# A change to a kernel

A Trainium2 kernel in raw Bass. Each change is traced through the code before it is run; then its result is given, and at the end why.

## The inputs

From the reference program:

~~~python
kernel_name = 'mk_prb_d1_jaxref_r8_c2b5ee'
~~~

The reference program's inputs, by name, type and shape:

~~~text
L0_attn_x: float32 [16, 256, 128]
L0_attn_Wq: float32 [128, 128]
L0_attn_bq: float32 [128]
L0_attn_Wk: float32 [128, 128]
L0_attn_bk: float32 [128]
L0_attn_Wv: float32 [128, 128]
L0_attn_bv: float32 [128]
L0_attn_Wq2: float32 [128, 128]
L0_attn_bq2: float32 [128]
L0_attn_Wk2: float32 [128, 128]
L0_attn_bk2: float32 [128]
L0_attn_Wv2: float32 [128, 128]
L0_attn_bv2: float32 [128]
L0_attn_Wo: float32 [128, 128]
L0_attn_bo: float32 [128]
L0_attn_gamma: float32 [128]
L0_attn_beta: float32 [128]
L0_ffn_wg: float32 [64, 128]
L0_ffn_shared_w1: float32 [768, 128]
L0_ffn_shared_w2: float32 [128, 384]
L0_ffn_expert_w1: float32 [64, 768, 128]
L0_ffn_expert_w2: float32 [64, 128, 384]
~~~

## The kernel

This version passes the check below. Parts that the changes do not touch are left out, as marked.

~~~python
import concourse.bass as bass
from concourse import mybir
from contextlib import ExitStack
def at_least(engine, semaphore, count):
    if count > 0:
        engine.wait_ge(semaphore, count)
def block_kernel(nc, x, weights_d, vectors_d, shared_w, expert_w, const_d, out):
    fp32, fp16, bf16, i32 = mybir.dt.float32, mybir.dt.float16, mybir.dt.bfloat16, mybir.dt.int32
    ALU, ACT, AX = mybir.AluOpType, mybir.ActivationFunctionType, mybir.AxisListType
    P = 128
    B, L, D = x.shape
    T = B * L
    NT = T // P
    TB = L // P
    E = expert_w.shape[0]
    M = 4
    NG = E // M
    CAP, TOPK = 160, 8
    REST = CAP - P
    FC = expert_w.shape[2] // P // 3
    ROW = D + E
    H, DH = 16, D // 16
    EPS_LN, EPS_ATT, EPS_QK = 1e-5, 1e-3, 1e-6
    LOW = -3.0e38
    RB = 4
    NR = NT // RB
    HALF = NT // 2
    EARLY = NT - NG
    assert NG == B and M * NT == P and P + REST == CAP and EARLY == 2 * NR
    ups = [('s', s) for s in range(EARLY)]
    for g in range(NG):
        ups += [('e', g, 0), ('e', g, 1), ('e', g, 2), ('s', EARLY + g), ('e', g, 3)]
    up_at = {u: n for n, u in enumerate(ups)}
    downs = [('s', s) for s in range(EARLY)]
    for g in range(NG + 1):
        downs += [('e', g - 1, 3)] * (g > 0)
        downs += [('e', g, 0), ('e', g, 1), ('e', g, 2), ('s', EARLY + g)] * (g < NG)
    down_at = {u: n for n, u in enumerate(downs)}
    x_uses = [('rows', r) for r in range(NR)] + [('before',), ('table', 0), ('table', 1), ('first', 0)]
    a_uses = [('counts', r) for r in range(NR)] + [('table', 0), ('table', 1)]
    q_uses = [('logits', r) for r in range(NR)]
    v_uses = [('fold',), ('fold bias',)]
    for g in range(NG):
        x_uses += [('pair', g)] + [('table', g + 2)] * (g + 2 < NG) + [('first', g + 1)] * (g + 1 < NG)
        a_uses += [('rest', g - 1), ('sum', g - 1)] * (g > 0) + [('same', g)] + [('table', g + 2)] * (g + 2 < NG)
        q_uses += [('qk', g), ('out', g), ('project', g)]
        v_uses += [('values', g), ('kq', g), ('out T', g)]
    a_uses += [('rest', NG - 1), ('sum', NG - 1)]
    x_at, a_at, q_at, v_at = ({u: n for n, u in enumerate(uses)} for uses in (x_uses, a_uses, q_uses, v_uses))
    scatters = [(0, 0), (0, 1)]
    for g in range(1, NG):
        scatters += [(g - 1, 2), (g - 1, 3), (g, 0), (g - 1, M), (g, 1)]
    scatters += [(NG - 1, 2), (NG - 1, 3), (NG - 1, M)]
    flip = scatters.index((NG - 1, 1))
    adds_to = {u: 1 if n > flip else (n + flip) % 2 for n, u in enumerate(scatters)}
    QUAD = 4
    ctx = ExitStack()
    with ctx:
        def sb(name, shape, dt=fp32):
            return ctx.enter_context(nc.sbuf_tensor(name, shape, dt))
        def sem(name):
            return ctx.enter_context(nc.semaphore(name))
        def dram(name, shape, dt=fp32):
            return nc.dram_tensor(name, shape, dt, kind="Internal").ap()
        xng = dram("xng", [T + P, ROW])
        cum_d = dram("cum_d", [E, NT, P], fp16)
        acc = [dram(f"acc{k}", [T + P, D]) for k in range(2)]
        cpack = sb("cpack", [P, const_d.shape[1]])
        k = 0
        def const(width):
            nonlocal k
            k += width
            return cpack[:, k - width:k]
        ident, upper_f, before_f = const(P), const(P), const(P)
        earlier, head = const(P), const(P)
# ... lines 76 to 81 left out
        before = sb("before", [P, P], fp16)
# ... lines 83 to 97 left out
        x_sb = sb("x_sb", [P, NT, D])
# ... lines 99 to 108 left out
        cumL = sb("cumL", [P, NG, P], fp16)
        cumR = sb("cumR", [P, NG, M, P], fp16)
# ... lines 111 to 113 left out
        ge, oh = sb("ge", [P, CAP], fp16), sb("oh", [P, CAP], fp16)
# ... lines 115 to 139 left out
        bank = [ctx.enter_context(nc.psum_tensor(f"bank{i}", [P, 512], fp32)) for i in range(8)]
        Y, X, A, AQ, AV = bank[3:8]
# ... lines 142 to 147 left out
        cumL_in, cumR_in = [sem(f"cumL_in{k}") for k in range(2)], [sem(f"cumR_in{k}") for k in range(2)]
# ... lines 149 to 152 left out
        acc_in = [[sem(f"acc_in{k}_{h}") for h in range(M)] for k in range(2)]
# ... lines 154 to 162 left out
        cnt_done, base_done, jb_done, hot_step, table_step, cnt_step, idx_ready = (sem(n) for n in
            ("cnt_done", "base_done", "jb_done", "hot_step", "table_step", "positions_counted", "idx_ready"))
        past_done = sem("past_done")
        small_done, v_ready = sem("small_copied"), sem("rest_tokens")
        x_full, x_done, a_full, a_done, q_full, q_done, v_full, v_done, y_full, y_done = (sem(n) for n in
            ("x_full", "x_done", "a_full", "a_done", "q_full", "q_done", "v_full", "v_done", "y_full", "y_done"))
# ... lines 169 to 173 left out
        y_stat, y_aggr, var2_ready, rstd2_ready, yg_ready, res_done = (sem(n) for n in
            ("y_stat", "y_aggr", "var2_ready", "rstd2_ready", "yg_ready", "res_done"))
        sum_done, fin_done = sem("sum_done"), sem("fin_done")
# ... lines 177 to 181 left out
        out_n = out[0:T, :].rearrange("(n p) d -> p n d", p=P)
        def tiles(r):
            return slice(RB * r, RB * r + RB)
        def h_view(n, which, width):
            return bank[(2 * n + 2 - which) % 3][:, 0:FC * width].rearrange("p (c n) -> p c n", c=FC)
        N_ACC = -(-((T + P) * D // P) // 1024)
        NA = NT // M
        def counts_r(eng, k, first, end):
            for m in range(M):
                src = cum_d.rearrange("(q m) j t -> m j q t", m=M)[m, first:end, :, :]
                eng.dma_start(cumR[32 * m + first:32 * m + end, :, m, :], src).then_inc(cumR_in[k], 16)
        def acc_back(k, r):
            h = RB * r // NA
            return ew[k][h][:, 0:NA * D].rearrange("p (n d) -> p n d", d=D)[:, RB * r - NA * h:RB * r - NA * h + RB, :]
        @block.sync
        def _(sp):
            def x_block(r):
                sp.dma_start(x_sb[:, tiles(r), :], xr[:, tiles(r), :]).then_inc(x_in[r], 16)
            def up_weights(g, m):
                sp.dma_start(ew[g % 2][m][:, 0:6 * P], expert_w[M * g + m, :, 0:6 * P]).then_inc(w_in[g % 2][m], 16)
            def down_weights(g, m):
                sp.dma_start(ew[g % 2][m][:, 6 * P:], expert_w[M * g + m, :, 6 * P:]).then_inc(wd_in[g % 2][m], 16)
# ... lines 204 to 221 left out
            def fill(part):
                i, k = part
                flat = acc[i].rearrange("(p r) d -> p (r d)", p=P)
                n = min(1024, flat.shape[1] - k)
                sp.dma_start(flat[:, k:k + n], (betas, zeros)[i][:, 0:n]).then_inc(acc_set[i], 16)
            def counts_l(k, first, end):
                for m in range(M):
                    src = cum_d.rearrange("(q m) j t -> m j q t", m=M)[m, first:end, :, :]
                    sp.dma_start(cumL[32 * m + first:32 * m + end, :, :], src).then_inc(cumL_in[k], 16)
            def cum_store(r):
                sp.wait_ge(a_done, a_at['counts', r] + 1)
                sp.dma_start(cum_d[:, tiles(r), :], cum[:, r % 4, :, :]).then_inc(cum_out[r], 16)
            def gates_store(h):
                sp.wait_ge(gw_ready, h + 1)
                n = slice(HALF * h, HALF * h + HALF)
                sp.dma_start(xng_g[:, n, :], lg[:, n, :]).then_inc(gw_out[h], 16)
            for r in range(NR):
                sp.wait_ge(xn_ready, RB * (r + 1))
                sp.dma_start(xng_x[:, tiles(r), :], xn[:, tiles(r), :]).then_inc(xn_out[r], 16)
                if r == 2:
                    sp.wait_ge(fill_set, 2)
# ... lines 243 to 264 left out
            for g in range(1, NG - 1):
# ... lines 266 to 268 left out
                up_weights(g + 1, 1)
                sp.wait_ge(a_full, a_at['rest', g - 1] + 1)
                down_weights(g + 1, 0)
                sp.wait_ge(h1_full, up_at['e', g, 2] + 1)
                up_weights(g + 1, 2)
                sp.wait_ge(y_full, down_at['e', g, 1] + 1)
                down_weights(g + 1, 1)
                sp.wait_ge(h1_full, up_at['s', EARLY + g] + 1)
                up_weights(g + 1, 3)
                sp.wait_ge(h1_full, up_at['e', g, 3] + 1)
# ... lines 279 to 281 left out
            def acc_load(k):
                sp.wait_ge(a_full, a_at['rest', NG - 2 + k] + 1)
                for g, m in [u for u in scatters if adds_to[u] == k][-M - 1:]:
                    sp.wait_ge(s_sc[m], 16 * (g + 1))
                for h in range(M):
                    n = slice(NA * h, NA * h + NA)
                    sp.dma_start(ew[k][h][:, 0:NA * D].rearrange("p (n d) -> p n d", d=D), acc_n[k][:, n, :]).then_inc(acc_in[k][h], 16)
            acc_load(0)
            acc_load(1)
            for r in range(0, NR, 2):
                sp.wait_ge(fin_done, r + 1)
                sp.dma_start(out_n[:, tiles(r), :], x_sb[:, tiles(r), :]).then_inc(out_sem, 16)
            sp.wait_ge(out_sem, 16 * NR)
        @block.gpsimd
        def _(pool):
            pool.memset(half[:, :], -0.5).then_inc(half_set, 1)
            pool.memset(zeros[:, :], 0.0).then_inc(fill_set, 1)
            def row_rstd(r):
                pool.wait_ge(var_ready, 2 * r + 2)
                if r == 0:
                    pool.wait_ge(half_set, 1)
                pool.tensor_tensor(rstd[:, tiles(r)], var[:, tiles(r)], half[:, 0:RB], ALU.pow).then_inc(rstd_ready, 1)
                pool.wait_ge(rstd_ready, r + 1)
                pool.tensor_tensor(nb[:, tiles(r)], negm[:, tiles(r)], rstd[:, tiles(r)], ALU.mult).then_inc(nb_ready, 1)
            def offset(r):
                pool.wait_ge(xn_out[r], 16)
                pool.wait_ge(x_full, x_at['rows', r] + 1)
                pool.tensor_tensor(xn[:, tiles(r), :], xn[:, tiles(r), :], bo_b.unsqueeze(1).to_broadcast([P, RB, D]), ALU.add).then_inc(xb_ready, 1)
            row_rstd(0)
            row_rstd(1)
# ... lines 312 to 332 left out
            def gates(h):
                n = slice(HALF * h, HALF * h + HALF)
                pool.wait_ge(ex_ready, h + 1)
                pool.wait_ge(wt_ready, h + 1)
                pool.tensor_tensor(lg[:, n, :], lg[:, n, :], wt[:, n].unsqueeze(2).to_broadcast([P, HALF, E]), ALU.mult).then_inc(gw_ready, 1)
# ... lines 338 to 353 left out
            def scatter(g, m):
# ... lines 355 to 367 left out
                pool.indirect_dma_start(out=acc[adds_to[g, m]],
                                        out_offset=bass.IndirectOffsetOnAxis(ap=idx, axis=0),
                                        in_=src, in_offset=None, compute_op=ALU.add).then_inc(s_sc[m], 16)
            def attention_rstd(k):
                n = slice(QUAD * TB * k, QUAD * TB * (k + 1))
                pool.wait_ge(var2_ready, QUAD * (k + 1))
                pool.tensor_tensor(rstd2[:, n], var2[:, n], half[:, 0:QUAD * TB], ALU.pow).then_inc(rstd2_ready, 1)
# ... lines 375 to 399 left out
        def _(act):
            def load_silu():
                act.activation(scrap[:, 0:1], half[:, 0:1], ACT.Silu)
            def load_exp():
                act.activation(scrap[:, 1:2], half[:, 0:1], ACT.Exp)
            def normalise(r):
                act.wait_ge(nb_ready, r + 1)
                for t in range(RB * r, RB * r + RB):
                    act.activation(xn[:, t, :], x_sb[:, t, :], ACT.Identity, scale=rstd[:, t:t + 1], bias=nb[:, t:t + 1]).then_inc(xn_ready, 1)
            def rows_copy(r):
                act.wait_ge(x_full, x_at['rows', r] + 1)
                act.activation(xT[:, r * RB * P:(r + 1) * RB * P], X[:, :], ACT.Copy).then_inc(x_done, 1)
            def logits_copy(r):
                act.wait_ge(q_full, q_at['logits', r] + 1)
                act.activation(lg[:, tiles(r), :].rearrange("p j e -> p (j e)"), AQ[:, 0:RB * E], ACT.Copy).then_inc(q_done, 1)
            def cum_copy(r):
                act.wait_ge(a_full, a_at['counts', r] + 1)
                if r > 3:
                    act.wait_ge(cum_out[r - 4], 16)
                act.activation(cum[:, r % 4, :, :].rearrange("e j t -> e (j t)"), A[0:E, :], ACT.Copy).then_inc(a_done, 1)
            def silu(unit):
                n = up_at[unit]
                width = P if unit[0] == 's' else CAP
                act.wait_ge(h2_full, n + 1)
                act.activation(si[:, n % 2, :, 0:width], h_view(n, 2, width), ACT.Silu).then_inc(si_done, 1)
            def exps(h):
                n = slice(HALF * h, HALF * h + HALF)
                act.wait_ge(topm_ready, h + 1)
                act.activation(topm[:, n, :], topm[:, n, :], ACT.Exp).then_inc(etop_ready, 1)
                act.wait_ge(lgm_ready, h + 1)
                act.activation(lg[:, n, :], lg[:, n, :], ACT.Exp).then_inc(ex_ready, 1)
# ... lines 431 to 450 left out
            def narrow_copy(q):
                act.wait_ge(x_full, x_at['table', q] + 1)
                at_least(act, idx_ready, q)
                act.activation(nar[:, :], X[:, 0:P + 2 * (M + 1)], ACT.Copy).then_inc(x_done, 1)
            def first_copy(g):
                p = g % 2
                act.wait_ge(x_full, x_at['first', g] + 1)
                if g > 1:
                    act.wait_ge(h1_full, up_at['e', g - 2, 3] + 1)
                act.activation(xe[:, p, 0:2, 0:P], X[:, P:3 * P].rearrange("p (m r) -> p m r", m=2), ACT.Copy).then_inc(xr_done, 1)
                act.activation(xe[:, p, :, P:CAP], X[:, 0:P].rearrange("p (m r) -> p m r", m=M), ACT.Copy).then_inc(x_done, 1)
            def pair_copy(g):
                act.wait_ge(x_full, x_at['pair', g] + 1)
                act.activation(xe[:, g % 2, 2:4, 0:P], X[:, 0:2 * P].rearrange("p (m r) -> p m r", m=2), ACT.Copy).then_inc(x_done, 1)
            def y_copy(g, m):
                act.wait_ge(y_full, down_at['e', g, m] + 1)
                at_least(act, s_sc[m], 16 * g)
                act.activation(ys[:, m, :], Y[:, 0:P], ACT.Copy,
                               scale=gath[:, g % 2, m, D + M * g + m:D + M * g + m + 1]).then_inc(y_done, 1)
            def rest_copy(g):
                act.wait_ge(wrest_done, g + 1)
                act.wait_ge(a_full, a_at['rest', g] + 1)
                act.activation(ys[:, M, :], A[:, 0:P], ACT.Copy, scale=wrest[:, g % 2:g % 2 + 1]).then_inc(a_done, 1)
            def sum_copy(g):
                act.wait_ge(a_full, a_at['sum', g] + 1)
                at_least(act, s_sc[M], 16 * g)
                act.activation(ys[:, M + 1, :], A[:, 0:P], ACT.Copy).then_inc(a_done, 1)
            def exp_of(a):
                act.wait_ge(q_done, q_at['qk', a] + 1)
                at_least(act, f_ready, a)
                act.activation(eu[:, :, :], u1[:, :, :], ACT.Exp, bias=cols[:, 7:8]).then_inc(eu_ready, 1)
            def values_copy(a):
                act.wait_ge(v_full, v_at['values', a] + 1)
                if a > 0:
                    act.wait_ge(q_full, q_at['out', a - 1] + 1)
                act.activation(vT[:, :], AV[:, 0:L], ACT.Identity, bias=bvc[:, 0:1]).then_inc(v_done, 1)
            def out_copy(a):
                act.wait_ge(v_full, v_at['out T', a] + 1)
                if a > 0:
                    act.wait_ge(q_full, q_at['project', a - 1] + 1)
                act.activation(oT_s[:, :], AV[:, 0:L], ACT.Copy).then_inc(v_done, 1)
            cum_copy(NR - 1)
            silu(('s', NR))
            load_exp()
            for h in range(2):
                exps(h)
            exp_of(0)
            load_silu()
            silu(('s', NR + 1))
            values_copy(0)
            narrow_copy(0)
            silu(('s', NR + 2))
            silu(('s', NR + 3))
            narrow_copy(1)
            out_copy(0)
            for s in range(NR + 4, NR + 6):
                silu(('s', s))
            first_copy(0)
            for s in range(NR + 6, EARLY):
                silu(('s', s))
            for g in range(NG):
                attend = g + 1 < B
                silu(('e', g, 0))
                if attend:
                    load_exp()
                if g > 0:
                    y_copy(g - 1, 3)
                if attend:
                    exp_of(g + 1)
                    load_silu()
                pair_copy(g)
                silu(('e', g, 1))
                if g > 0:
                    rest_copy(g - 1)
                if attend:
                    values_copy(g + 1)
                y_copy(g, 0)
                silu(('e', g, 2))
                if g > 0:
                    sum_copy(g - 1)
                y_copy(g, 1)
                silu(('s', EARLY + g))
                if g + 2 < NG:
                    narrow_copy(g + 2)
                silu(('e', g, 3))
                if attend:
                    out_copy(g + 1)
                y_copy(g, 2)
                if g + 1 < NG:
                    first_copy(g + 1)
            y_copy(NG - 1, 3)
            rest_copy(NG - 1)
            sum_copy(NG - 1)
            for r in range(1, NR, 2):
                act.wait_ge(fin_done, r + 1)
                act.dma_start(out_n[:, tiles(r), :], x_sb[:, tiles(r), :]).then_inc(out_sem, 16)
        @block.vector
        def _(dve):
            dve.memset(ones[:, :], 1.0).then_inc(ones_set, 1)
            def statistics(r):
                dve.wait_ge(x_in[r], 16)
                for t in range(RB * r, RB * r + RB):
                    dve.bn_stats(st[:, t, :], x_sb[:, t, :]).then_inc(stat_d, 1)
                dve.wait_ge(stat_d, RB * (r + 1))
                for t in range(RB * r, RB * r + RB):
                    dve.bn_aggr(mv[:, t, :], st[:, t, :]).then_inc(aggr_d, 1)
                dve.wait_ge(aggr_d, RB * (r + 1))
                dve.tensor_scalar(var[:, tiles(r)], mv[:, tiles(r), 1], EPS_LN, None, ALU.add).then_inc(var_ready, 1)
                dve.tensor_scalar(negm[:, tiles(r)], mv[:, tiles(r), 0], -1.0, None, ALU.mult).then_inc(var_ready, 1)
            def shared_mul(s):
                n = up_at['s', s]
                dve.wait_ge(si_done, n + 1)
                dve.wait_ge(h1_full, n + 1)
                if s > 1:
                    dve.wait_ge(y_full, down_at['s', s - 2] + 1)
                dve.tensor_tensor(acs[:, s % 2, :, :], si[:, n % 2, :, 0:P], h_view(n, 1, P), ALU.mult).then_inc(ac_done, 1)
            def expert_mul(g, m):
                n = up_at['e', g, m]
                dve.wait_ge(si_done, n + 1)
                dve.wait_ge(h1_full, n + 1)
                if g > 1:
                    dve.wait_ge(a_full, a_at['rest', g - 2] + 1)
                dve.tensor_tensor(ac[:, g % 2, m, :, :], si[:, n % 2, :, :], h_view(n, 1, CAP), ALU.mult).then_inc(ac_done, 1)
            def shared_add(s):
                dve.wait_ge(y_full, down_at['s', s] + 1)
                dve.wait_ge(xn_ready, s + 1)
                dve.tensor_tensor(x_sb[:, s, :], x_sb[:, s, :], Y[:, 0:P], ALU.add).then_inc(y_done, 1)
            def largest(r):
                dve.wait_ge(q_done, q_at['logits', r] + 1)
                for t in range(RB * r, RB * r + RB):
                    dve.max(top[:, t, :], lg[:, t, :]).then_inc(top_ready, 1)
            def chosen(r):
# ... lines 583 to 586 left out
                if r > 1:
                    dve.wait_ge(a_full, a_at['counts', r - 2] + 1)
                dve.tensor_scalar(mask[:, r % 2, :, :], left[:, :, :], LOW / 3, None, ALU.is_lt).then_inc(mask_ready, 1)
            def less_max(h):
                n = slice(HALF * h, HALF * h + HALF)
                dve.wait_ge(left_ready, HALF * (h + 1))
                dve.tensor_tensor(topm[:, n, :], top[:, n, :], top[:, n, 0:1].to_broadcast([P, HALF, TOPK]), ALU.subtract).then_inc(topm_ready, 1)
                dve.tensor_tensor(lg[:, n, :], lg[:, n, :], top[:, n, 0:1].to_broadcast([P, HALF, E]), ALU.subtract).then_inc(lgm_ready, 1)
            def weights_of(h):
                n = slice(HALF * h, HALF * h + HALF)
                dve.wait_ge(etop_ready, h + 1)
                dve.tensor_reduce(tsum[:, n], topm[:, n, :], AX.X, ALU.add).then_inc(tsum_ready, 1)
                dve.wait_ge(tsum_ready, h + 1)
                dve.reciprocal(wt[:, n], tsum[:, n]).then_inc(wt_ready, 1)
            def fold_bias():
                dve.wait_ge(v_full, v_at['fold bias',] + 1)
                dve.wait_ge(s_vec, 16)
                dve.scalar_tensor_tensor(bqk1[:, :], AV[:, 0:2 * D], 1.0, vpack[:, 0:2 * D], ALU.add, ALU.add).then_inc(fold_done, 1)
                dve.tensor_tensor(bvc[:, :], AV[:, 2 * D:2 * D + 1], bcol[:, 3:4], ALU.add).then_inc(v_done, 1)
            statistics(0)
            statistics(1)
            statistics(2)
            dve.memset(cumR[:, :, :, :], 0.0).then_inc(cumR_set, 1)
            for r in range(NR):
                largest(r)
# ... lines 612 to 616 left out
                if r == 1:
                    dve.wait_ge(s_const, 16)
                    dve.tensor_copy(jb[:, :, :, 0], jrow[:, :].unsqueeze(1).to_broadcast([P, NG, M + 1])).then_inc(jb_done, 1)
                    dve.tensor_scalar(past[:, :], cols[:, 5:6], 1.0, None, ALU.add).then_inc(past_done, 1)
                if r == 6:
                    less_max(0)
                    fold_bias()
            def tiles_before():
                for k in range(2):
                    dve.wait_ge(cumL_in[k], 16 * M)
                dve.tensor_copy(cnt_f[:, :], cumL[:, :, P - 1]).then_inc(cnt_done, 1)
                dve.wait_ge(x_full, x_at['before',] + 1)
                dve.tensor_copy(base[:, :], X[:, 0:NG]).then_inc(base_done, 1)
                dve.wait_ge(cnt_done, 1)
                dve.tensor_tensor(nxt[:, :], X[:, 0:NG], cnt_f[:, :], ALU.add).then_inc(x_done, 1)
            def tile_bases():
                dve.wait_ge(base_done, 1)
                dve.tensor_tensor(jb[:, :, 0:M, 1], base[:, :].unsqueeze(2).to_broadcast([P, NG, M]),
                                  block4[:, :].unsqueeze(1).to_broadcast([P, NG, M]), ALU.mult).then_inc(jb_done, 1)
                dve.tensor_copy(jb[:, :, M, 1], base[:, :]).then_inc(jb_done, 1)
            def table_hot(q):
# ... lines 638 to 643 left out
                dve.wait_ge(hot_step, 3 * q + 1)
                dve.scalar_tensor_tensor(oh[:, :], slot[:, :], nxt[:, q:q + 1], ge[:, :], ALU.is_lt, ALU.mult).then_inc(hot_step, 1)
                dve.wait_ge(hot_step, 3 * q + 2)
                dve.tensor_tensor(ohr[:, :, :], oh[:, P:CAP].unsqueeze(1).to_broadcast([P, M, REST]),
                                  block4[:, :].unsqueeze(2).to_broadcast([P, M, REST]), ALU.mult).then_inc(hot_step, 1)
            small = nar[:, P:P + 2 * (M + 1)].rearrange("p (k a) -> p k a", a=2)
            def table_compare(q):
                dve.wait_ge(x_done, x_at['table', q] + 1)
                dve.tensor_tensor(thr[:, :], cols[:, 0:M + 1], small[:, :, 1], ALU.subtract).then_inc(table_step, 1)
                dve.tensor_scalar(hit[:, :], small[:, :, 0], 0.0, None, ALU.is_gt).then_inc(table_step, 1)
                dve.wait_ge(a_full, a_at['table', q] + 1)
                dve.wait_ge(table_step, 4 * q + 1)
                dve.tensor_scalar(le[:, M, :], nar[:, 0:P], thr[:, M:M + 1], None, ALU.is_le, ALU.add, accum_out=cnt[:, M:M + 1]).then_inc(cnt_step, 1)
                for m in range(M):
                    last = dve.tensor_scalar(le[:, m, :], A[:, m * P:(m + 1) * P], thr[:, m:m + 1], None, ALU.is_le, ALU.add,
                                             accum_out=cnt[:, m:m + 1])
                    if m < M - 1:
                        last.then_inc(cnt_step, 1)
                last.then_inc(a_done, 1)
            def table_tokens(q):
                dve.wait_ge(a_done, a_at['table', q] + 1)
                dve.wait_ge(cnt_step, M * (q + 1))
                dve.scalar_tensor_tensor(tok[:, :], cnt[:, :], float(NT), small[:, :, 0], ALU.mult, ALU.add).then_inc(table_step, 1)
                dve.wait_ge(table_step, 4 * q + 3)
                if q == 0:
                    dve.wait_ge(past_done, 1)
                dve.scalar_tensor_tensor(tok[:, :], tok[:, :], past[:, 0:1], hit[:, :], ALU.subtract, ALU.mult).then_inc(table_step, 1)
                dve.wait_ge(table_step, 4 * q + 4)
                if q > 3:
                    for m in range(M):
                        dve.wait_ge(s_sc[m], 16 * (q - 3))
                dve.tensor_scalar(idx_g[:, q % 4, :], tok[:, :], cols[:, 5:6], None, ALU.add).then_inc(idx_ready, 1)
                dve.tensor_scalar(v_rest[:, q:q + 1], tok[:, M:M + 1], cols[:, 5:6], None, ALU.add).then_inc(v_ready, 1)
            def rest_gate(g):
                dve.wait_ge(g_in[g % 2][M], 16 * (g // 2) + 16)
                dve.tensor_tensor(wr_t[:, :], gath[:, g % 2, M, D + M * g:D + M * g + M], block4[:, :], ALU.mult).then_inc(wr_step, 1)
                dve.wait_ge(wr_step, g + 1)
                if g > 1:
                    dve.wait_ge(a_done, a_at['rest', g - 2] + 1)
                dve.tensor_reduce(wrest[:, g % 2:g % 2 + 1], wr_t[:, :], AX.X, ALU.add).then_inc(wrest_done, 1)
            def rest_repeat(g):
                if g == 0:
                    dve.wait_ge(ones_set, 1)
                else:
                    dve.wait_ge(a_full, a_at['same', g - 1] + 1)
                dve.wait_ge(v_ready, g + 1)
                dve.tensor_scalar(vrep[:, :], ones[:, :], v_rest[:, g:g + 1], None, ALU.mult).then_inc(vrep_ready, 1)
            def rest_same(g):
                dve.wait_ge(a_full, a_at['same', g] + 1)
                dve.tensor_scalar(eq[:, g % 2, :], A[:, 0:P], v_rest[:, g:g + 1], None, ALU.is_equal).then_inc(a_done, 1)
            def rest_first(g):
# ... lines 695 to 701 left out
                if g > 1:
                    dve.wait_ge(s_sc[M], 16 * (g - 1))
                dve.tensor_scalar(idx_r[:, g % 2:g % 2 + 1], vr[:, :], cols[:, 5:6], None, ALU.add).then_inc(idxr_ready, 1)
            def queries_keys(a):
                dve.wait_ge(q_full, q_at['qk', a] + 1)
                dve.wait_ge(fold_done, 1)
                at_least(dve, eu_ready, a)
                dve.tensor_tensor(u1[:, :, :], AQ[:, :].rearrange("p (j n) -> p j n", j=TB),
                                  bqk1[:, :].unsqueeze(1).to_broadcast([P, TB, 2 * D]), ALU.add).then_inc(q_done, 1)
            def features(a):
                dve.wait_ge(eu_ready, a + 1)
                if a > 0:
                    dve.wait_ge(v_full, v_at['kq', a - 1] + 1)
                dve.scalar_tensor_tensor(f[:, :, :].rearrange("p j n -> p (j n)"), eu[:, :, :].rearrange("p j n -> p (j n)"), 1.0,
                                         u1[:, :, :].rearrange("p j n -> p (j n)"), ALU.min, ALU.max).then_inc(f_ready, 1)
            def qk_product(a):
                dve.wait_ge(f_ready, a + 1)
                dve.tensor_tensor(qk[:, :, :], f[:, :, 0:D], f[:, :, D:2 * D], ALU.mult).then_inc(qk_ready, 1)
            def qk_sum(a):
                dve.wait_ge(qk_ready, a + 1)
                dve.tensor_reduce(qks[:, :, :], qk[:, :, :].rearrange("p j (h d) -> p j h d", h=H), AX.X, ALU.add).then_inc(qks_step, 1)
            def qk_inverse(a):
                dve.wait_ge(qks_step, 2 * a + 1)
                dve.tensor_scalar(qks[:, :, :], qks[:, :, :], EPS_QK, None, ALU.add).then_inc(qks_step, 1)
                dve.wait_ge(qks_step, 2 * a + 2)
                dve.reciprocal(rq[:, :, :], qks[:, :, :]).then_inc(rq_ready, 1)
            def heads(a):
                dve.wait_ge(v_full, v_at['kq', a] + 1)
                if a > 0:
                    dve.wait_ge(q_full, q_at['out', a - 1] + 1)
                dve.tensor_tensor(S_s[:, :], AV[:, 0:P], head[:, :], ALU.mult).then_inc(v_done, 1)
            def attention_scale(a):
                dve.wait_ge(q_full, q_at['out', a] + 1)
                dve.wait_ge(rq_ready, a + 1)
                if a > 0:
                    dve.wait_ge(v_full, v_at['out T', a - 1] + 1)
                dve.tensor_tensor(o_s[:, :, :].rearrange("p j (h d) -> p (j h) d", h=H),
                                  AQ[:, 0:TB * D].rearrange("p (n d) -> p n d", d=DH),
                                  rq[:, :, :].rearrange("p j h -> p (j h)").unsqueeze(2).to_broadcast([P, TB * H, DH]),
                                  ALU.mult).then_inc(q_done, 1)
            def attention_y(a):
                n = slice(TB * a, TB * a + TB)
                dve.wait_ge(q_full, q_at['project', a] + 1)
                dve.wait_ge(xb_ready, (TB * a + TB - 1) // RB + 1)
                dve.tensor_tensor(xn[:, n, :], AQ[:, 0:TB * D].rearrange("p (j n) -> p j n", j=TB), xn[:, n, :], ALU.add).then_inc(q_done, 1)
            def attention_stats(a):
                n = slice(TB * a, TB * a + TB)
                dve.wait_ge(q_done, q_at['project', a] + 1)
                for j in range(TB):
                    dve.bn_stats(st2[:, j, :], xn[:, TB * a + j, :]).then_inc(y_stat, 1)
                dve.wait_ge(y_stat, TB * (a + 1))
                for j in range(TB):
                    dve.bn_aggr(mv2[:, TB * a + j, :], st2[:, j, :]).then_inc(y_aggr, 1)
                dve.wait_ge(y_aggr, TB * (a + 1))
                dve.tensor_scalar(var2[:, n], mv2[:, n, 1], EPS_ATT, None, ALU.add).then_inc(var2_ready, 1)
            def finish(a):
                dve.wait_ge(rstd2_ready, a // QUAD + 1)
                at_least(dve, res_done, TB * a)
                for j in range(TB):
                    t = TB * a + j
                    dve.scalar_tensor_tensor(yg[:, j, :], xn[:, t, :], mv2[:, t, 0:1], gamma_b, ALU.subtract, ALU.mult).then_inc(yg_ready, 1)
                dve.wait_ge(yg_ready, TB * (a + 1))
                dve.wait_ge(y_done, down_at['s', TB * a + TB - 1] + 1)
                for j in range(TB):
                    t = TB * a + j
                    dve.scalar_tensor_tensor(x_sb[:, t, :], yg[:, j, :], rstd2[:, t:t + 1], x_sb[:, t, :], ALU.mult, ALU.add).then_inc(res_done, 1)
            less_max(1)
            shared_mul(NR)
            queries_keys(0)
            for h in range(2):
                weights_of(h)
            shared_add(NR)
            features(0)
            tiles_before()
            table_hot(0)
            tile_bases()
            shared_mul(NR + 1)
            qk_product(0)
            qk_sum(0)
            heads(0)
            table_compare(0)
            table_tokens(0)
            shared_mul(NR + 2)
            table_hot(1)
            shared_add(NR + 1)
            qk_inverse(0)
            attention_scale(0)
            shared_mul(NR + 3)
            shared_add(NR + 2)
            table_compare(1)
            table_tokens(1)
            shared_mul(NR + 4)
            shared_add(NR + 3)
            attention_y(0)
            shared_mul(NR + 5)
            shared_add(NR + 4)
            attention_stats(0)
            shared_add(NR + 5)
            shared_mul(NR + 6)
            shared_add(NR + 6)
            shared_mul(NR + 7)
            shared_add(NR + 7)
            for g in range(NG):
                a = g + 1
                rest_repeat(g)
                rest_gate(g)
                expert_mul(g, 0)
                if a < B:
                    queries_keys(a)
                if g + 2 < NG:
                    table_hot(g + 2)
                if a < B:
                    features(a)
                    qk_product(a)
                    qk_sum(a)
                expert_mul(g, 1)
                if g >= QUAD:
                    finish(g - QUAD)
                if a < B:
                    qk_inverse(a)
                expert_mul(g, 2)
                if a < B:
                    heads(a)
                rest_same(g)
                rest_first(g)
                if a == B:
                    finish(B - 4)
                shared_mul(EARLY + g)
                if a < B:
                    attention_scale(a)
                else:
                    finish(B - 3)
                if g + 2 < NG:
                    table_compare(g + 2)
                expert_mul(g, 3)
                if g + 2 < NG:
                    table_tokens(g + 2)
                if a < B:
                    attention_y(a)
                shared_add(EARLY + g)
                if a < B:
                    attention_stats(a)
            for a in range(B - 2, B):
                finish(a)
            dve.wait_ge(res_done, TB * B)
            for k, step in ((0, sum_done), (1, fin_done)):
                for r in range(NR):
                    if r % 2 == 0:
                        dve.wait_ge(acc_in[k][r // 2], 16)
                    if k == 1:
                        dve.wait_ge(sum_done, r + 1)
                    dve.tensor_tensor(x_sb[:, tiles(r), :], x_sb[:, tiles(r), :], acc_back(k, r), ALU.add).then_inc(step, 1)
        @block.tensor
        def _(pe):
            def rows_up(r):
                pe.wait_ge(xn_ready, RB * (r + 1))
                at_least(pe, x_done, x_at['rows', r])
                for j in range(RB):
                    last = pe.transpose(X[:, j * P:(j + 1) * P], xn[:, RB * r + j, :], ident)
                last.then_inc(x_full, 1)
            def logits(r):
                pe.wait_ge(x_done, x_at['rows', r] + 1)
                if r == 0:
                    pe.wait_ge(s_wg, 16)
                at_least(pe, q_done, q_at['logits', r])
                for j in range(RB):
                    t = RB * r + j
                    last = pe.matmul(AQ[:, j * E:(j + 1) * E], xT[:, t * P:(t + 1) * P], wg_s[:, :], start=True, stop=True)
                last.then_inc(q_full, 1)
            def counts(r):
                pe.wait_ge(mask_ready, r + 1)
                pe.wait_ge(cast_done, 3)
                at_least(pe, a_done, a_at['counts', r])
                for j in range(RB):
                    last = pe.matmul(A[0:E, j * P:(j + 1) * P], mask[:, r % 2, j, :], upper[:, :], start=True, stop=True)
                last.then_inc(a_full, 1)
            def fold_weights():
                pe.matmul(AV[:, 0:D], wqT_s, w2_s[:, 0, :], start=True, stop=True)
                pe.matmul(AV[:, D:2 * D], wkT_s, w2_s[:, 1, :], start=True, stop=True)
                pe.matmul(AV[:, 2 * D:3 * D], wvT_s, w2_s[:, 2, :], start=True, stop=True).then_inc(v_full, 1)
            def fold_bias():
                pe.wait_ge(brep_done, 2)
                pe.wait_ge(v_done, v_at['fold bias',])
                for k in range(2):
                    pe.matmul(AV[:, k * D:(k + 1) * D], brep[:, k, :], w2_s[:, k, :], start=True, stop=True)
                pe.matmul(AV[:, 2 * D:2 * D + 1], w2_s[:, 2, :], bcol[:, 2:3], start=True, stop=True).then_inc(v_full, 1)
            def shared_up(s):
                n = up_at['s', s]
                pe.wait_ge(x_done, x_at['rows', s // RB] + 1)
                for half_ in (1, 0):
                    if half_ == 1:
                        at_least(pe, ac_done, n - 1)
                    else:
                        at_least(pe, si_done, n)
                    for c in range(FC):
                        k = half_ * FC + c
                        last = pe.matmul(h_view(n, half_ + 1, P)[:, c, :], shw[:, k * P:(k + 1) * P], xT[:, s * P:(s + 1) * P],
                                         start=True, stop=True)
                    last.then_inc(h2_full if half_ else h1_full, 1)
            def shared_down(s):
                pe.wait_ge(ac_done, up_at['s', s] + 1)
                at_least(pe, y_done, down_at['s', s])
                for c in range(FC):
                    last = pe.matmul(Y[:, 0:P], acs[:, s % 2, c, :], shw[:, (2 * FC + c) * P:(2 * FC + c + 1) * P],
                                     start=(c == 0), stop=(c == FC - 1))
                last.then_inc(y_full, 1)
            def tiles_before():
                for k in range(2):
                    pe.wait_ge(cumL_in[k], 16 * M)
                pe.wait_ge(x_done, x_at['before',])
                pe.matmul(X[:, 0:NG], before[:, :], cumL[:, :, P - 1], start=True, stop=True).then_inc(x_full, 1)
            def table(q):
                pe.wait_ge(hot_step, 3 * q + 3)
                pe.wait_ge(a_done, a_at['table', q])
                if q == 0:
                    pe.wait_ge(jb_done, 3)
                    for k in range(2):
                        pe.wait_ge(cumR_in[k], 16 * M)
                pe.matmul(A[:, :], oh[:, 0:P], cumR[:, q, :, :].rearrange("p m t -> p (m t)"), start=True, stop=True).then_inc(a_full, 1)
                pe.wait_ge(x_done, x_at['table', q])
                pe.matmul(X[:, P:P + 8], oh[:, 0:P], jb[:, q, 0:M, :].rearrange("p m a -> p (m a)"), start=True, stop=True)
                pe.matmul(X[:, 0:P], ohr[:, :, :].rearrange("p m r -> p (m r)"), cumL[:, q, :], start=True, stop=True)
                pe.matmul(X[:, P + 8:P + 10], ohr[:, :, :].rearrange("p m r -> p (m r)"), jb[:, q, M, :], start=True, stop=True).then_inc(x_full, 1)
            def first_rows(g):
                p = g % 2
                pe.wait_ge(x_done, x_at['first', g])
                for k, m in enumerate((M, 0, 1)):
                    pe.wait_ge(g_in[p][m], 16 * (g // 2) + 16)
                    last = pe.transpose(X[:, k * P:(k + 1) * P], gath[:, p, m, 0:D], ident)
                last.then_inc(x_full, 1)
            def pair_rows(g):
                p = g % 2
                pe.wait_ge(x_done, x_at['pair', g])
                for k, m in enumerate((2, 3)):
                    pe.wait_ge(g_in[p][m], 16 * (g // 2) + 16)
                    last = pe.transpose(X[:, k * P:(k + 1) * P], gath[:, p, m, 0:D], ident)
                last.then_inc(x_full, 1)
            def up(g, m):
                p, n = g % 2, up_at['e', g, m]
                pe.wait_ge(x_done, (x_at['first', g] if m < 2 else x_at['pair', g]) + 1)
                if m < 2:
                    pe.wait_ge(xr_done, g + 1)
                pe.wait_ge(w_in[p][m], 16 * (g // 2) + 16)
                for half_ in (1, 0):
                    if half_ == 1:
                        pe.wait_ge(ac_done, n - 1)
                    else:
                        pe.wait_ge(si_done, n)
                    for c in range(FC):
                        k = half_ * FC + c
                        last = pe.matmul(h_view(n, half_ + 1, CAP)[:, c, :], ew[p][m][:, k * P:(k + 1) * P], xe[:, p, m, :],
                                         start=True, stop=True)
                    last.then_inc(h2_full if half_ else h1_full, 1)
            def down(g, m):
                pe.wait_ge(ac_done, up_at['e', g, m] + 1)
                pe.wait_ge(y_done, down_at['e', g, m])
                pe.wait_ge(wd_in[g % 2][m], 16 * (g // 2) + 16)
                for c in range(FC):
                    last = pe.matmul(Y[:, 0:P], ac[:, g % 2, m, c, 0:P], ew[g % 2][m][:, (6 + c) * P:(7 + c) * P],
                                     start=(c == 0), stop=(c == FC - 1))
                last.then_inc(y_full, 1)
            def down_rest(g):
                pe.wait_ge(a_done, a_at['rest', g])
                for c in range(FC):
                    for m in range(M):
                        last = pe.matmul(A[32 * m:32 * m + 32, 0:P], ac[:, g % 2, m, c, P:CAP], ew[g % 2][m][:, (6 + c) * P:(7 + c) * P],
                                         start=(c == 0), stop=(c == FC - 1))
                last.then_inc(a_full, 1)
            def rest_sum(g):
                pe.wait_ge(a_done, a_at['sum', g])
                pe.matmul(A[:, 0:P], eq[:, g % 2, :], ys[:, M, :], start=True, stop=True).then_inc(a_full, 1)
            def rest_turn(g):
                pe.wait_ge(vrep_ready, g + 1)
                pe.wait_ge(a_done, a_at['same', g])
                pe.transpose(A[:, 0:P], vrep[:, :], ident).then_inc(a_full, 1)
            def queries_keys(a):
                pe.wait_ge(q_done, q_at['qk', a])
                for j in range(TB):
                    t = TB * a + j
                    last = pe.matmul(AQ[:, j * 2 * D:(j + 1) * 2 * D], xT[:, t * P:(t + 1) * P], wqkv[:, 0:2 * D], start=True, stop=True)
                last.then_inc(q_full, 1)
            def values(a):
                pe.wait_ge(v_done, v_at['values', a])
                pe.matmul(AV[:, 0:L], wqkv[:, 2 * D:3 * D], xT[:, a * L:(a + 1) * L], start=True, stop=True).then_inc(v_full, 1)
            def keys_queries(a):
                pe.wait_ge(f_ready, a + 1)
                pe.wait_ge(v_done, v_at['kq', a])
                for j in range(TB):
                    last = pe.matmul(AV[:, 0:P], f[:, j, D:2 * D], f[:, j, 0:D], start=(j == 0), stop=(j == TB - 1))
                last.then_inc(v_full, 1)
            def attention_out(a):
                pe.wait_ge(v_done, v_at['kq', a] + 1)
                pe.wait_ge(q_done, q_at['out', a])
                for j in range(TB):
                    last = pe.matmul(AQ[:, j * D:(j + 1) * D], vT[:, j * P:(j + 1) * P], S_s[:, :], start=True, stop=True)
                last.then_inc(q_full, 1)
            def out_T(a):
                pe.wait_ge(q_done, q_at['out', a] + 1)
                pe.wait_ge(v_done, v_at['out T', a])
                for j in range(TB):
                    last = pe.transpose(AV[:, j * P:(j + 1) * P], o_s[:, j, :], ident)
                last.then_inc(v_full, 1)
            def out_projection(a):
                pe.wait_ge(v_done, v_at['out T', a] + 1)
                pe.wait_ge(q_done, q_at['project', a])
                for j in range(TB):
                    last = pe.matmul(AQ[:, j * D:(j + 1) * D], oT_s[:, j * P:(j + 1) * P], wo_s, start=True, stop=True)
                last.then_inc(q_full, 1)
            pe.wait_ge(s_ident, 16)
            rows_up(0)
            for r in range(NR):
                logits(r)
                if r == 0:
                    pe.wait_ge(s_shw, 16)
                shared_up(r)
                if r == 3:
                    pe.wait_ge(s_w, 16)
                    fold_weights()
                if r == 6:
                    fold_bias()
                if r > 0:
                    counts(r - 1)
                if r + 1 < NR:
                    rows_up(r + 1)
                shared_down(r)
            counts(NR - 1)
            shared_up(NR)
            queries_keys(0)
            shared_up(NR + 1)
            shared_down(NR)
            values(0)
            tiles_before()
            keys_queries(0)
            shared_up(NR + 2)
            table(0)
            shared_down(NR + 1)
            attention_out(0)
            shared_up(NR + 3)
            shared_down(NR + 2)
            table(1)
            out_T(0)
            shared_up(NR + 4)
            shared_down(NR + 3)
            out_projection(0)
            shared_up(NR + 5)
            shared_down(NR + 4)
            first_rows(0)
            shared_up(NR + 6)
            shared_down(NR + 5)
            shared_up(NR + 7)
            shared_down(NR + 6)
            shared_down(NR + 7)
            for g in range(NG):
                a = g + 1
                up(g, 0)
                if g > 0:
                    down(g - 1, 3)
                if a < B:
                    queries_keys(a)
                up(g, 1)
                pair_rows(g)
                if g > 0:
                    down_rest(g - 1)
                if a < B:
                    values(a)
                down(g, 0)
                up(g, 2)
                if g > 0:
                    rest_sum(g - 1)
                down(g, 1)
                if a < B:
                    keys_queries(a)
                rest_turn(g)
                shared_up(EARLY + g)
                if a < B:
                    attention_out(a)
                if g + 2 < NG:
                    table(g + 2)
                up(g, 3)
                if a < B:
                    out_T(a)
                down(g, 2)
                if g + 1 < NG:
                    first_rows(g + 1)
                if a < B:
                    out_projection(a)
                shared_down(EARLY + g)
            down(NG - 1, 3)
            down_rest(NG - 1)
            rest_sum(NG - 1)
def kernel(**inputs):
    import numpy as _np
    import concourse.bacc as _bacc
    from concourse import mybir as _mybir
    from concourse.bass_utils import run_bass_kernel_spmd as _run
    a = {n: _np.asarray(v) for n, v in inputs.items()}
    P, M = 128, 4
    x = a['L0_attn_x']
    B, L, D = x.shape
    NT = B * L // P
    def packed(w1, w2):
        up = _np.swapaxes(w1, -1, -2)
        down = _np.swapaxes(w2, -1, -2)
        c = down.shape[-2] // P
        down = down.reshape(down.shape[:-2] + (c, P, D))
        down = _np.swapaxes(down, -3, -2).reshape(down.shape[:-3] + (P, c * D))
        return _np.concatenate([up, down], axis=-1)
    def layer(n):
        return a['L0_attn_' + n]
    arrays = {'x': x}
    arrays['weights'] = _np.concatenate(
        [layer('Wq').T, layer('Wk').T, layer('Wv').T, layer('Wq2'), layer('Wk2'), layer('Wv2'), layer('Wo'),
         a['L0_ffn_wg'].T] + [layer(n)[:, None] for n in ('bq', 'bk', 'bv', 'bv2')], axis=1)
    arrays['vectors'] = _np.concatenate([layer(n) for n in ('bq2', 'bk2', 'bo', 'gamma', 'beta')])
    arrays['shared_w'] = packed(a['L0_ffn_shared_w1'], a['L0_ffn_shared_w2'])
    arrays['expert_w'] = packed(a['L0_ffn_expert_w1'], a['L0_ffn_expert_w2'])
    p = _np.arange(P)
    row, col = p[:, None], p[None, :]
    rest = P + p % 32
    cols = _np.stack([p, p, p, p, rest, B * L + p, B * L + p + P, -_np.ones(P)], axis=1)
    block4 = (row // 32 == _np.arange(M)[None, :])
    jrow = _np.concatenate([block4 * (row % 32 + 1), row % 32 + 1], axis=1)
    constants = [
        row == col,
        row <= col,
        (row // 32 == col // 32) & (row < col),
        col < row,
        row // 8 == col // 8,
        _np.broadcast_to(_np.arange(160)[None, :], (P, 160)),
        cols, block4, jrow]
    arrays['constants'] = _np.concatenate(constants, axis=1).astype(_np.float32)
    nc = _bacc.Bacc("TRN2", target_bir_lowering=False, num_devices=1)
    given, args = {}, []
    for n, v in arrays.items():
        v = _np.ascontiguousarray(v)
        given[f"in_{n}"] = v
        args.append(nc.dram_tensor(f"in_{n}", v.shape, _mybir.dt.from_np(v.dtype), kind="ExternalInput").ap())
    args.append(nc.dram_tensor("out_0", (B * L + P, D), _mybir.dt.float32, kind="ExternalOutput").ap())
    block_kernel(nc, *args)
    r = _run(nc, [given], core_ids=[0])
    return r.results[0]["out_0"][:B * L].reshape(B, L, D)
~~~

## The check

Each version is built for the chip and then run in the instruction-level simulator with its race detector on. The run must end, and the outputs must be finite and agree with the reference within bounds. A version can fail by a data race, a semaphore race, a deadlock, NaN or inf, wrong values, a read of memory that it has not written, or a refusal by the build. The simulator fills memory that was never written with NaN and refuses most reads of bytes that still belong to an earlier tile. The race detector takes semaphore waits and drains, with what follows from them, as order. Queue order serves between TensorE's matmuls and transposes, except in the row-tile case below; on another engine it does not order a compute instruction's write after an earlier compute instruction's read, whatever the distance. It also counts as data races, when nothing orders them, two engines on one PSUM bank and 32-partition quadrant, reads included; two matmuls from different row tiles of one tiling mode into one bank and quadrant; and two Pool instructions in which different Q7 cores both read or both write the same 16 partitions, the cores being counted from each operand's start partition. A wait on an engine's compute instruction covers its earlier compute instructions. Most reads of SBUF or PSUM bytes last written under another tensor's name are refused, padding included.

## Change 1, to the kernel above

~~~diff
--- before.py
+++ after.py
@@ -915,9 +915,10 @@
                 pe.wait_ge(a_done, a_at['table', q])
                 if q == 0:
                     pe.wait_ge(jb_done, 3)
-                    for k in range(2):
-                        pe.wait_ge(cumR_in[k], 16 * M)
-                pe.matmul(A[:, :], oh[:, 0:P], cumR[:, q, :, :].rearrange("p m t -> p (m t)"), start=True, stop=True).then_inc(a_full, 1)
+                for m in range(M):
+                    rows = slice(32 * m, 32 * m + 32)
+                    last = pe.matmul(A[:, m * P:(m + 1) * P], oh[rows, 0:P], cumL[rows, q, :], start=True, stop=True)
+                last.then_inc(a_full, 1)
                 pe.wait_ge(x_done, x_at['table', q])
                 pe.matmul(X[:, P:P + 8], oh[:, 0:P], jb[:, q, 0:M, :].rearrange("p m a -> p (m a)"), start=True, stop=True)
                 pe.matmul(X[:, 0:P], ohr[:, :, :].rearrange("p m r -> p (m r)"), cumL[:, q, :], start=True, stop=True)
~~~

### Trace

1. The diff has one hunk, inside TensorE's `table(q)`.
- Removed: the `q == 0` waits `pe.wait_ge(cumR_in[k], 16 * M)` for k = 0, 1.
- Removed: the single matmul `A[:, :] = oh[:, 0:P].T @ cumR[:, q, :, :]` (K = 128, N = 512) and its increment of `a_full`.
- Added: four matmuls, m = 0..3, with operands `oh[rows, 0:P]` and `cumL[rows, q, :]`, `rows = 32m:32m+32`, output `A[:, m*P:(m+1)*P]`, each `start=True, stop=True`; the last increments `a_full`.
- Touched: bank `A` (`bank[5]`), `oh`, `cumL`, `cumR`, `cumR_in`, `a_full`.

2. Sizes. `M * NT == P` gives NT = 32, NR = 8, `EARLY == 2 * NR` = 16, so NG = B = 16. `table(q)` runs for q = 0, 1 in the prologue and q = g + 2 = 2..15 in the loop. `cumL` is [128, 16, 128] fp16, so q = 15 is in bounds.

3. Are the values the same? `counts_r` loads expert (q, m) into `cumR[32m + j, q, m, :]`, and `dve.memset(cumR..., 0.0)` zeroes the other blocks. The old column block m is therefore the sum over partitions 32m..32m+31 of `oh[p, r] * cumR[p, q, m, t]`. `counts_l` loads the same `src` into `cumL[32m + j, q, :]`. The new matmul m sums `oh[p, r] * cumL[p, q, t]` over those same 32 partitions. The arithmetic matches block for block, provided both loaders cover the same `first:end` ranges; their calls are left out.

4. Has `cumL` landed before the new reads? TensorE's `tiles_before()` executes `pe.wait_ge(cumL_in[k], 16 * M)` for both k, and the program order is `tiles_before()`, `keys_queries(0)`, `shared_up(NR + 2)`, `table(0)`. The count 64 equals four DMAs of 16 per semaphore in `counts_l`. That wait closes the question, under the name `cumL`.

5. `oh`: `pe.wait_ge(hot_step, 3 * q + 3)` is kept (3 for q = 0, 24 for q = 7, 48 for q = 15) and covers the write to `oh`, the increment reaching 3q + 2. The wait that guards the overwrite of `oh` for the next q is in lines 638 to 643, left out. The later matmuls of `table` still read `oh` and end in `x_full`.

6. The removed waits. No printed TensorE instruction reads `cumR` any more. `cumR_in` is now incremented with no printed waiter; an unwaited count blocks nothing. The callers of `counts_r` are left out. No fault follows from the printed lines here.

7. Semaphore count. `a_full` still gains one per `table(q)`, so `a_at['table', q] + 1` in `table_compare` is unchanged: with 8 `counts` uses, table 0 is index 8 and DVE waits for 9; table 1 waits for 10. `pe.wait_ge(a_done, a_at['table', q])` still keeps earlier readers of `A` ahead of the first write. No deadlock arises.

8. Legality. Both operands are fp16 in SBUF, K = 32, M = 128, N = 128. The Trainium skill, "TensorE: Matmul & The Clock Gate", states that the row position of a tile comes from the start partition of `lhsT`/`rhs`, at 0, 32, 64 or 96, and that such K = 32 matmuls in distinct row groups run concurrently. Both operands start at 32m; the output starts at partition 0. The four instructions sit at tiles (0,0), (32,0), (64,0), (96,0), all allowed positions.

9. Where do the four outputs land? `A` is one [128, 512] fp32 tensor, 2048 bytes per partition, one bank. For q = 0: m = 0 writes bytes 0..511, m = 1 bytes 512..1023, m = 2 bytes 1024..1535, m = 3 bytes 1536..2047, each on partitions 0..127, all four quadrants. The same holds for q = 7 and q = 15.

10. Does anything order matmul m against m + 1? The loop holds no wait and no drain, and only `last` carries an increment. The Trainium skill, "PSUM — Partial Sum Buffer", states that different row tiles cannot access one bank at the same time, that software must synchronise them, and that two such writes into one bank and quadrant raised the collision error when measured; disjoint columns do not help. The check grants queue order between TensorE instructions except across row tiles, and counts exactly this pair as a data race. `down_rest` differs: its writes `A[32m:32m+32, 0:P]` are column tiles in separate quadrants with full-height operands. So m = 0 (row tile 0) and m = 1 (row tile 32) conflict in bank 5.

11. Written-bits. Each `start=True` clears the bank's bits but not data, and nothing accumulates, so the values would survive in a serial run.

12. Weighing. Data, counts and waits close; the operands are at legal positions. The conflict of step 10 is present on every schedule, first at `table(0)` between m = 0 and m = 1. A refusal by the build is only a lesser possibility, unsupported by the printed lines. The forecast is a data race on bank `A`.

Verdict before the run: it fails with a data race (chance of passing: 3 in 100).

### Result

The version failed with a data race.

~~~text
PsumBankConflict: PSUM bank conflict (core 0): PE WRITE(bank5) and the earlier PE WRITE(bank5) both use PSUM bank 5, partitions 0-31, and nothing orders them: the earlier instruction is PE instruction #202 and engine PE is only synchronized with PE instructions through #193. PSUM collision: two Tensor Engine matmuls from different row tiles (stationary operands at SBUF partitions 0 and 32, tiling mode 32x128) write the same PSUM bank quadrant (partitions 0-127 and 0-127) without ordering. The PE array runs different row tiles of one tiling mode concurrently; on trn2 this is NRT error 1004 (PSUM_COLLISION) at 4 or more fp32 columns per matmul and silently wrong sums at 1-2 columns.
Prior Instruction I-4590 :  PE Matmult wait:S[jb_done]>=3 out=[dt.float32@bank5_set:[[512, 128], [1, 128]]] in=[dt.float16@cumL_set:[[2048, 32], [1, 128]], dt.float16@oh_set:[[160, 32], [1, 128]]] start_tensor_calc=True stop_tensor_calc=True tile_size=(32, 128) tile_position=(0, 0) 
Current Instruction I-4591 :  PE Matmult out=[dt.float32@bank5_set+128:[[512, 128], [1, 128]]] in=[dt.float16@cumL_set+65536:[[2048, 32], [1, 128]], dt.float16@oh_set+5120:[[160, 32], [1, 128]]] start_tensor_calc=True stop_tensor_calc=True tile_size=(32, 128) tile_position=(32, 0) 
~~~

## Trying a fix

Step 10 found this fault: I-4590 at tile (0, 0) and I-4591 at tile (32, 0) both write bank 5, partitions 0-127, unordered. A repair can make each row tile's matmul wait for its predecessor's completion; a dedicated semaphore keeps `a_full` counts intact.

~~~diff
--- before.py
+++ after.py
@@ -163,5 +163,5 @@
         cnt_done, base_done, jb_done, hot_step, table_step, cnt_step, idx_ready = (sem(n) for n in
             ("cnt_done", "base_done", "jb_done", "hot_step", "table_step", "positions_counted", "idx_ready"))
-        past_done = sem("past_done")
+        past_done, row_step = sem("past_done"), sem("row_step")
         small_done, v_ready = sem("small_copied"), sem("rest_tokens")
         x_full, x_done, a_full, a_done, q_full, q_done, v_full, v_done, y_full, y_done = (sem(n) for n in
@@ -918,5 +918,9 @@
                 for m in range(M):
                     rows = slice(32 * m, 32 * m + 32)
+                    if m > 0:
+                        pe.wait_ge(row_step, 3 * q + m)
                     last = pe.matmul(A[:, m * P:(m + 1) * P], oh[rows, 0:P], cumL[rows, q, :], start=True, stop=True)
+                    if m < M - 1:
+                        last.then_inc(row_step, 1)
                 last.then_inc(a_full, 1)
                 pe.wait_ge(x_done, x_at['table', q])
~~~

Three increments per `table(q)` make the waits 3q+1, 3q+2 and 3q+3; each counts only matmuls already issued, so none can deadlock, and the largest is 48. The fourth matmul alone raises `a_full`, after the others have completed. One semaphore is added, which should fit. What remains is a fault hidden behind the first: an ordering that left-out lines drew from the removed `cumR_in` waits, or loader ranges that differ. Both seem unlikely. Chance of passing: 88 in 100.

The patched version failed with a semaphore race.

~~~text
SemaphoreRace: The program ends on core 0 but no engine of the core is ordered after these semaphore increments. Wait for each on core 0 before the program ends (a plain Pool drain also waits for Pool's own DMAs):
  semaphore $138 cumR_in1: SP (I-138) (incremented it to 16), SP (I-139) (incremented it to 32), SP (I-140) (incremented it to 48), SP (I-141) (incremented it to 64)
~~~

### A second try, on top of the first

The run shows the first fault gone: the bank-5 report has disappeared, and another fault that it hid shows. At the program's end no engine is ordered after SP's DMAs I-138 to I-141, which raise `cumR_in1` to 64. These are the M = 4 DMAs of one `counts_r` call with k = 1, each adding 16. Change 1 deleted TensorE's `pe.wait_ge(cumR_in[k], 16 * M)`, the only printed wait on them, and step 6 passed over that. While these loads stay, a repair needs a wait for 64 before the end. `table(q)` reads only `cumL`, so the wait need not return there; SP's final waits suit it. `cumR_in[0]` lost its wait too and gets one, though the message does not name it. The calls of `counts_r` are left out, so its body stays.

~~~diff
--- before.py
+++ after.py
@@ -293,4 +293,6 @@
                 sp.dma_start(out_n[:, tiles(r), :], x_sb[:, tiles(r), :]).then_inc(out_sem, 16)
             sp.wait_ge(out_sem, 16 * NR)
+            for k in range(2):
+                sp.wait_ge(cumR_in[k], 16 * M)
         @block.gpsimd
         def _(pool):
~~~

Both semaphores should reach 64, the count that the passing kernel waited for, so the new waits are satisfied and order SP after all eight loads. Nothing follows them in SP's section, so they delay no instruction in another engine's section and cannot close a cycle. The end-of-program report lists only `cumR_in1`, so no second unwaited count is expected. The remaining risk is wrong values, should the left-out calls load `cumL` and `cumR` differently. Chance of passing: 95 in 100.

The patched version passed the check.

The run confirms that the bank-5 conflict and the unwaited `cumR_in1` increments are both gone and that the values agree; the patched version was not run on a chip. The patch cures both faults. The `row_step` waits give up any overlap of the four row tiles. `cumR` is still cleared and loaded although no printed line reads it; its memset and loads are the next place to mend. The message of the first try names no increment of `cumR_in0`, so the runs do not show that the new wait on `cumR_in[0]` was needed; what else ordered those increments is not in the printed lines.

## Why change 1 failed

The rule, from the Trainium skill, "PSUM — Partial Sum Buffer": different row tiles may not write one bank and quadrant at once, and software must order them. Before the change, one matmul over all 128 partitions left no such pair. With 128 columns per matmul, a chip would raise `PSUM_COLLISION` (status 1004; not run on a chip).

The second rule is the check's: some engine has to be ordered after every DMA's semaphore increment before the program ends. TensorE's wait on `cumR_in[1]` in `table(0)` supplied that order for the four loads with k = 1; deleting it left no engine ordered after their increments at the program's end.

The trace in hindsight. Step 10 decided the first fault, on the tile positions of step 8 and the bytes of step 9. Step 6 did see that `cumR_in` had no printed waiter left, but it was wrong to find no fault in that: an unwaited count blocks nothing, yet where DMAs raise it some engine has to be ordered after their increments before the program ends, and the run of the first try failed on that. So the waits did not all close, as step 12 had it. The doubt of step 12 about the build is settled: the build accepted the four matmuls. The equal values of step 3, which rested on left-out loader calls, are borne out by the run of the patched version.

To carry over. When a change splits a matmul along the contraction into partition slices of `lhsT` and `rhs` that fall in different row tiles, list each piece's row tile, tiling mode, output bank and quadrants; pieces of one tiling mode from different row tiles into one bank and quadrant need separate banks or quadrants, or a wait or an explicit drain between them, even on disjoint columns. When it also deletes a wait on DMAs' increments, find what else is ordered after those increments before the program ends; if nothing is, add a wait for them or remove the instructions that make them.
